# A change to a kernel

A Trainium2 kernel in Tile. Each change is traced through the code before it is run; then its result is given, and at the end why.

## The inputs

The reference program's inputs, by name, type and shape:

~~~text
x: float32 [8, 256, 256]
ctx_1024: float32 [8, 120, 256]
L0_attn_Wq: float32 [256, 1024]
L0_attn_Wk: float32 [256, 1024]
L0_attn_Wv: float32 [256, 1024]
L0_attn_Wo: float32 [1024, 256]
L0_attn_bo: float32 [256]
L0_xattn_Wq: float32 [256, 256]
L0_xattn_Wk: float32 [256, 256]
L0_xattn_Wv: float32 [256, 256]
L0_xattn_gru_wih: float32 [768, 256]
L0_xattn_gru_whh: float32 [768, 256]
L0_xattn_gru_bih: float32 [768]
L0_xattn_gru_bhh: float32 [768]
L0_xattn_slot_norm_w: float32 [256]
L0_xattn_input_norm_w: float32 [256]
L0_ffn_gate_w: float32 [256, 8]
L0_ffn_gate_b: float32 [8]
L0_ffn_sh_w1: float32 [256, 1024]
L0_ffn_sh_b1: float32 [1024]
L0_ffn_sh_w2: float32 [1024, 256]
L0_ffn_sh_b2: float32 [256]
L0_ffn_ew1: float32 [8, 256, 1024]
L0_ffn_eb1: float32 [8, 1024]
L0_ffn_ew2: float32 [8, 1024, 256]
L0_ffn_eb2: float32 [8, 256]
~~~

## The kernel

This version passes the check below. Parts that the changes do not touch are left out, as marked.

~~~python
from contextlib import ExitStack
from functools import partial
import concourse.bass as bass
import concourse.tile as tile
from concourse import mybir
from concourse.bass import ds, ts
from concourse.masks import make_identity
from concourse._compat import with_exitstack
F32 = mybir.dt.float32
I32 = mybir.dt.int32
U16 = mybir.dt.uint16
AF = mybir.ActivationFunctionType
ALU = mybir.AluOpType
AX = mybir.AxisListType
B, S, D = 8, 256, 256
NT = B * S
MC = 120
H, HD = 16, 64
NE, FF = 8, 1024
P = 128
DC = D // P
BLK = 512
NBLK = NT // BLK
NSUB = BLK // P
BPB = BLK // S
NPAIR = H // 2
FC = FF // P
ITERS = 3
RT = 256
NSTEP = NT // RT
NPAIRT = 2 * NT // RT
NSINGLE = (2 * NT + NE * (P - 1)) // P - 2 * NPAIRT
NTILE = NPAIRT + NSINGLE
TILES = [t for k in range(NSINGLE) for t in (2 * k, 2 * k + 1, NPAIRT + k)]
TILES += range(2 * NSINGLE, NPAIRT)
ROWS = NE * NT + RT
SHARED_FIRST = 4
DW = D + 16
LN_EPS = 1e-5
RMS_EPS = 1e-6
ATT_EPS = 1e-6
TOPK_EPS = 1e-9
NEG = -1e9
LNEXP = "natural_log_exp_and_others"
SIGTANH = "sigmoid_and_others"
@with_exitstack
def decoder_kernel(
# ... lines 48 to 65 left out
    vecs: bass.AP,
    rows: bass.AP,
    b2: bass.AP,
    out: bass.AP,
):
    nc = tc.nc
    const = ctx.enter_context(tc.tile_pool(name="const", bufs=1))
    act = ctx.enter_context(tc.tile_pool(name="act", bufs=1))
    stat = ctx.enter_context(tc.tile_pool(name="stat", bufs=4))
    pools = {}
    def big(name):
        return pools["big"].tile([P, 2, 512], F32, tag="big", name=name)
    def bank(name):
        return pools["bk"].tile([P, 512], F32, tag="bk", name=name)
    flip = [0]
    def evac(dst, src):
        flip[0] ^= 1
        if flip[0]:
            nc.vector.tensor_copy(dst, src)
        else:
            nc.scalar.copy(dst, src)
    XW = [act.tile([P, NSUB, DW], F32, tag=f"X{i}", name=f"X{i}") for i in range(NBLK)]
    X = [t[:, :, 0:D] for t in XW]
    XT = [act.tile([P, DC, BLK], F32, tag=f"XT{i}", name=f"XT{i}") for i in range(NBLK)]
    def load_x(i):
        nc.sync.dma_start(X[i], x[ts(i, BLK), :].rearrange("(n p) d -> p n d", p=P))
    ident = const.tile([P, P], F32, name="ident")
    make_identity(nc, ident)
    ones = const.tile([P, P], F32, name="ones")
    nc.vector.memset(ones, 1.0)
    eps_ln = const.tile([P, 1], F32, name="eps_ln")
    nc.vector.memset(eps_ln, LN_EPS)
    eps_rms = const.tile([P, 1], F32, name="eps_rms")
    nc.vector.memset(eps_rms, RMS_EPS)
    eps_att = const.tile([P, 1], F32, name="eps_att")
    nc.vector.memset(eps_att, ATT_EPS)
    def power(dst, src, exponent, **kw):
        nc.scalar.activation(dst, src, AF.Ln, **kw)
        nc.scalar.activation(dst, dst, AF.Exp, scale=exponent)
    mask = const.tile([P, 384], F32, name="mask")
    nc.vector.memset(mask, 0.0)
    for c0 in (0, 256):
        nc.gpsimd.affine_select(
            out=mask[:, c0 : c0 + P],
            in_=mask[:, c0 : c0 + P],
            compare_op=ALU.is_ge,
            fill=NEG,
            base=0,
            pattern=[[-1, P]],
            channel_multiplier=1,
        )
    rank = const.tile([P, NE], F32, name="rank")
    nc.gpsimd.iota(
        rank, pattern=[[-1, NE]], base=NE, channel_multiplier=0, allow_small_or_imprecise_dtypes=True
    )
    xd = tc.dram_tile([ROWS, DW], F32, name="xd")
    yd = tc.dram_tile([2 * (NT + 1), D], F32, name="yd")
    for i in range(NBLK):
        nc.gpsimd.memset(XW[i][:, :, D:DW], 0.0)
        nc.gpsimd.iota(
            XW[i][:, :, D],
            pattern=[[2 * P, NSUB]],
            base=2 * (i * BLK + 1),
            channel_multiplier=2,
            allow_small_or_imprecise_dtypes=True,
        )
    for h in range(2):
        nc.sync.dma_start(
            X[0][:, ts(h, NSUB // 2), :], x[ts(h, BLK // 2), :].rearrange("(n p) d -> p n d", p=P)
        )
    vec_sb = const.tile([P, vecs.shape[1]], F32, name="vec_sb")
    bo_sb = const.tile([P, D], F32, name="bo_sb")
    gate_sb = const.tile([P, DC, NE], F32, name="gate_sb")
# ... lines 139 to 144 left out
    xwq_sb = const.tile([P, DC, D], F32, name="xwq_sb")
    xwk_sb = const.tile([P, DC, D], F32, name="xwk_sb")
    xwv_sb = const.tile([P, DC, D], F32, name="xwv_sb")
    wih_sb = const.tile([P, DC, 3 * D], F32, name="wih_sb")
    whh_sb = const.tile([P, DC, 3 * D], F32, name="whh_sb")
    def load_stage2():
        for t, w in ((xwk_sb, xwk), (xwq_sb, xwq), (xwv_sb, xwv), (wih_sb, wihT), (whh_sb, whhT), (gate_sb, gate_w)):
            nc.sync.dma_start(t, w.rearrange("(c p) o -> p c o", p=P))
    cs = ctx.enter_context(tc.tile_pool(name="cs", bufs=1, side="right"))
    c_sb = cs.tile([MC, B, D], F32, name="c_sb")
    cr = cs.tile([MC, B], F32, name="cr")
    def context_normed(j):
        if 0 <= j < B:
            csq = cs.tile([MC, D], F32, tag="csq", name=f"csq_{j}")
            nc.scalar.activation(csq, c_sb[:, j, :], AF.Square, accum_out=cr[:, j : j + 1])
        if j == B:
            power(cr, cr, -0.5, bias=eps_rms[:MC], scale=1.0 / D)
        b = j - B - 1
        if 0 <= b < B:
            nc.gpsimd.tensor_tensor(
                c_sb[:, b, :], c_sb[:, b, :], cr[:, b : b + 1].to_broadcast([MC, D]), ALU.mult
            )
    def load_shared():
        w1_sb = sh.tile([P, DC, FF], F32, name="sh1")
        w2_sb = sh.tile([P, FC, D], F32, name="sh2")
        nc.sync.dma_start(w1_sb, sh_w1.rearrange("(c p) f -> p c f", p=P))
        nc.sync.dma_start(w2_sb, sh_w2.rearrange("(c p) d -> p c d", p=P))
        return w1_sb, w2_sb
    def to_feature_major(i):
        for dc in range(DC):
            pt = bank(f"xt_{i}_{dc}")
            for n in range(NSUB):
                nc.tensor.transpose(pt[:, ts(n, P)], X[i][:, n, ts(dc, P)], ident)
            evac(XT[i][:, dc, :], pt)
    def moments(x, mv=None, parts=None):
        if mv is None:
            mv = stat.tile([P, NSUB, 2], F32, tag="mv", name="mv")
        for n in range(x.shape[1]) if parts is None else parts:
            st = stat.tile([P, 6], F32, tag="bnst", name="bnst")
            nc.vector.bn_stats(st, x[:, n, :])
            nc.vector.bn_aggr(mv[:, n, :], st)
        return mv
    def root(x, mv):
        k = x.shape[1]
        rstd = stat.tile([P, NSUB], F32, tag="rstd", name="rstd")[:, 0:k]
        step = stat.tile([P, NSUB], F32, tag="step", name="step")[:, 0:k]
        power(rstd, mv[:, 0:k, 1], -0.5, bias=eps_ln)
        nc.vector.scalar_tensor_tensor(step, mv[:, 0:k, 1], LN_EPS, rstd, ALU.add, ALU.mult)
        nc.vector.scalar_tensor_tensor(step, step, -0.5, rstd, ALU.mult, ALU.mult)
        nc.vector.scalar_tensor_tensor(rstd, step, 1.5, rstd, ALU.add, ALU.mult)
        return rstd
    def scaled(x, mv, rstd, parts):
        for n in parts:
            nc.vector.tensor_scalar(
                x[:, n, :], x[:, n, :], mv[:, n, 0:1], rstd[:, n : n + 1], ALU.subtract, ALU.mult
            )
    def normalize(x, mv):
        scaled(x, mv, root(x, mv), range(x.shape[1]))
    MV = {}
    def layernorm(x):
        normalize(x, moments(x))
    ctx.enter_context(tc.manual_schedule(engines={mybir.EngineType.PE, mybir.EngineType.Activation}))
    with (
        tc.tile_pool(name="a1", bufs=1) as a1,
        tc.tile_pool(name="a2", bufs=2) as a2,
        tc.tile_pool(name="a4", bufs=4) as a4,
        tc.manual_schedule(engines={mybir.EngineType.DVE, mybir.EngineType.Pool}),
    ):
        psum1 = ExitStack()
        ps_s = psum1.enter_context(tc.tile_pool(name="ps_s", bufs=3, space=bass.MemoryType.PSUM))
        ps_o = psum1.enter_context(tc.tile_pool(name="ps_o", bufs=2, space=bass.MemoryType.PSUM))
        ps_m = psum1.enter_context(tc.tile_pool(name="ps_m", bufs=3, space=bass.MemoryType.PSUM))
        pools["bk"] = ps_m
        wq_sb = a1.tile([P, DC, H * HD], F32, name="wq_sb")
        wk_sb = a1.tile([P, DC, H * HD], F32, name="wk_sb")
        wv_sb = a1.tile([P, DC, H * HD], F32, name="wv_sb")
        wo_sb = a1.tile([P, NPAIR, D], F32, name="wo_sb")
# ... lines 222 to 234 left out
        V = [None] * NBLK
        OT = [None] * NBLK
        steps = [(i, pr, bi) for i in range(NBLK) for pr in range(NPAIR) for bi in range(BPB)]
        live = {}
        def project(g, which):
            i, pr = divmod(g, NPAIR)
            w = (wq_sb, wk_sb)[which]
            pq = bank(f"pq_{g}_{which}")
            for dc in range(DC):
                nc.tensor.matmul(pq, w[:, dc, ts(pr, P)], XT[i][:, dc, :], start=dc == 0, stop=dc == DC - 1)
            t = a4.tile([P, BLK], F32, tag=f"qk{which}", name=f"qk_{g}_{which}")
            nc.vector.tensor_copy(t, pq)
            qk[g, which] = t
        def values(i, n, hf):
            if V[i] is None:
                V[i] = a2.tile([P, NSUB, H * HD], F32, tag="v", name=f"v_{i}")
            pv = bank(f"pv_{i}_{n}_{hf}")
            for dc in range(DC):
                nc.tensor.matmul(
                    pv, XT[i][:, dc, ts(n, P)], wv_sb[:, dc, ts(hf, 512)], start=dc == 0, stop=dc == DC - 1
                )
            nc.vector.tensor_copy(V[i][:, n, ts(hf, 512)], pv)
        def scores(k):
            i, pr, bi = steps[k]
            g = i * NPAIR + pr
            qT, kT = qk[g, 0], qk[g, 1]
            t0 = bi * S
            pp = [ps_s.tile([P, 512], F32, tag="pp", name=f"pp_{k}_{h}") for h in range(2)]
            rows2 = [slice(h * HD, (h + 1) * HD) for h in range(2)]
            for h, r in enumerate(rows2):
                nc.tensor.matmul(pp[h][:, 0:P], qT[r, ds(t0, P)], kT[r, ds(t0, P)], start=True, stop=True)
            for h, r in enumerate(rows2):
                nc.tensor.matmul(pp[h][:, P:384], qT[r, ds(t0 + P, P)], kT[r, ds(t0, S)], start=True, stop=True)
            live[k] = pp
        seg = (slice(0, P), slice(P, 384))
        def least(k):
            pp = live.pop(k)
            sc = a4.tile([P, 2, 384], F32, tag="sc", name=f"sc_{k}")
            nmax = stat.tile([P, 2, 2], F32, tag="nmax", name="nmax")
            for h in range(2):
                for t in range(2):
                    nc.vector.tensor_tensor_reduce(
                        out=sc[:, h, seg[t]],
                        in0=pp[h][:, seg[t]],
                        in1=mask[:, seg[t]],
                        scale=-(HD**-0.5),
                        scalar=3.0e38,
                        op0=ALU.add,
                        op1=ALU.min,
                        accum_out=nmax[:, t, h : h + 1],
                    )
            sums = stat.tile([P, 2, 2], F32, tag="sums", name="sums")
            for h in range(2):
                for t in range(2):
                    nc.scalar.activation(
                        sc[:, h, seg[t]],
                        sc[:, h, seg[t]],
                        AF.Exp,
                        scale=-1.0,
                        bias=nmax[:, t, h : h + 1],
                        accum_out=sums[:, t, h : h + 1],
                    )
            live[k] = sc, sums
        def weigh(k):
            sc, sums = live[k]
            nc.vector.reciprocal(sums, sums)
            for t in range(2):
                w = seg[t].stop - seg[t].start
                nc.gpsimd.tensor_tensor(
                    sc[:, :, seg[t]],
                    sc[:, :, seg[t]],
                    sums[:, t, :].unsqueeze(2).to_broadcast([P, 2, w]),
                    ALU.mult,
                )
        def split(k):
            sc, sums = live.pop(k)
            n = 2 * 384
            planes = a2.tile([P, 2, n], U16, tag="planes", name=f"planes_{k}")
            nc.scalar.copy(planes, sc.rearrange("p h c -> p (h c)").bitcast(U16).rearrange("p (n w) -> p w n", w=2))
            turned = a2.tile([P, 2 * n // P, P], U16, tag="turned", name=f"turned_{k}")
            nc.sync.dma_start_transpose(turned, planes.rearrange("p w n -> p (w n)"))
            live[k] = turned
        def joined(k):
            turned = live.pop(k)
            pT = a2.tile([P, 2, 384], F32, tag="pT", name=f"pT_{k}")
            nc.vector.tensor_copy(
                pT.rearrange("p h c -> p (h c)").bitcast(U16).rearrange("p (n w) -> p w n", w=2),
                turned.rearrange("p (w c) q -> p w (c q)", w=2),
            )
            live[k] = pT
        def attend_values(k):
            i, pr, bi = steps[k]
            pT = live.pop(k)
            if OT[i] is None:
                OT[i] = a2.tile([P, NPAIR, BLK], F32, tag="ot", name=f"ot_{i}")
            po = ps_o.tile([P, 512], F32, tag="po", name=f"po_{k}")[:, 0:S]
            for c, q0 in ((0, 0), (1, P)):
                for h in range(2):
                    nc.tensor.matmul(
                        po[ts(h, HD), q0:S],
                        V[i][:, 2 * bi + c, ts(2 * pr + h, HD)],
                        pT[:, h, 0:S] if c == 0 else pT[:, h, S:384],
                        start=c == 0,
                        stop=c == 1,
                    )
            if i + 1 < NBLK:
                nc.scalar.copy(OT[i][:, pr, ts(bi, S)], po)
            else:
                nc.vector.tensor_copy(OT[i][:, pr, ts(bi, S)], po)
        def add_bo(i):
            nc.gpsimd.tensor_tensor(X[i], X[i], bo_sb.unsqueeze(1).to_broadcast([P, NSUB, D]), ALU.add)
        def outputs(i, n):
            py = bank(f"py_{i}_{n}")[:, 0:D]
            for pr in range(NPAIR):
                nc.tensor.matmul(py, OT[i][:, pr, ts(n, P)], wo_sb[:, pr, :], start=pr == 0, stop=pr == NPAIR - 1)
            nc.vector.tensor_tensor(X[i][:, n, :], py, X[i][:, n, :], ALU.add)
            MV[i] = moments(X[i], MV.get(i), (n,))
        def between(i, j):
            nxt, prev = i + 1 < NBLK, i > 0
            if nxt and j == 0:
                to_feature_major(i + 1)
                add_bo(i + 1)
            if nxt and j in V_AT:
                values(i + 1, *divmod(V_AT.index(j), 2))
            if prev and nxt:
                if j in O_AT:
                    outputs(i - 1, O_AT.index(j))
                if j == O_AT[-1] + 1:
                    RS[i - 1] = root(X[i - 1], MV[i - 1])
                half = j - O_AT[-1] - 1
                if half in (0, 1):
                    scaled(X[i - 1], MV[i - 1], RS[i - 1], range(2 * half, 2 * half + 2))
                if j == 2 * NPAIR - 1:
                    to_feature_major(i - 1)
            if i in (1, 2):
                context_normed(2 * NPAIR * (i - 1) + j - 3)
        V_AT = (2, 3, 4, 6, 7, 8, 10, 11)
        O_AT = (1, 5, 9, 12)
        RS = {}
        ahead = 3
        idle = ps_s.tile([P, 512], F32, tag="pp", name="idle")
        def keep_running(n):
            for _ in range(n):
                nc.tensor.matmul(idle[:, 0:P], ones, ones, start=True, stop=True)
        pt0 = [bank(f"xt_0_{dc}") for dc in range(DC)]
        keep_running(8)
# ... lines 381 to 385 left out
        for dc in range(DC):
            evac(XT[0][:, dc, :], pt0[dc])
        keep_running(1)
        add_bo(0)
        for which in range(2):
            project(0, which)
        for k in range(2):
            scores(k)
            least(k)
        weigh(0)
        values(0, 0, 0)
        split(0)
        values(0, 0, 1)
        weigh(1)
        split(1)
        for which in range(2):
            project(1, which)
        scores(2)
        least(2)
        for n in range(1, NSUB):
            for hf in range(2):
                values(0, n, hf)
        project(2, 0)
        for k in range(len(steps)):
            i, j = divmod(k, 2 * NPAIR)
            if k + ahead - 1 < len(steps):
                weigh(k + ahead - 1)
            if k + ahead < len(steps):
                scores(k + ahead)
                least(k + ahead)
            if k + ahead - 1 < len(steps):
                split(k + ahead - 1)
            joined(k)
            if k + 5 < 2 * NBLK * NPAIR:
                project(*divmod(k + 5, 2))
            elif k >= len(steps) - NSUB:
                outputs(NBLK - 2, k - len(steps) + NSUB)
            between(i, j)
            attend_values(k)
        normalize(X[NBLK - 2], MV[NBLK - 2])
        for n in range(NSUB):
            outputs(NBLK - 1, n)
        normalize(X[NBLK - 1], MV[NBLK - 1])
        psum1.close()
        pools["big"] = ctx.enter_context(tc.tile_pool(name="ps_big", bufs=2, space=bass.MemoryType.PSUM))
        pools["bk"] = ctx.enter_context(tc.tile_pool(name="ps_bk", bufs=4, space=bass.MemoryType.PSUM))
    sh = ctx.enter_context(tc.tile_pool(name="sh", bufs=1, side="right"))
    fr = ctx.enter_context(tc.tile_pool(name="fr", bufs=1, side="right"))
    fr2 = ctx.enter_context(tc.tile_pool(name="fr2", bufs=2, side="right"))
    stage2 = ExitStack()
    bp = stage2.enter_context(tc.tile_pool(name="bp", bufs=1))
    b1 = stage2.enter_context(tc.tile_pool(name="b1", bufs=1))
    b2p = stage2.enter_context(tc.tile_pool(name="b2", bufs=2))
    shared = load_shared()
    zeros = b1.tile([P, DW], F32, name="zeros")
    nc.gpsimd.memset(zeros, 0.0)
    nc.sync.dma_start(
        xd.rearrange("(p r) d -> p r d", p=P), zeros.unsqueeze(1).to_broadcast([P, ROWS // P, DW])
    )
    fh = ctx.enter_context(tc.tile_pool(name="fh", bufs=2, side="right"))
    nsub_all = NBLK * NSUB
    hot1 = fr.tile([P, nsub_all, NE], F32, name="hot1")
    hot2 = fr.tile([P, nsub_all, NE], F32, name="hot2")
    wt1 = fr.tile([P, nsub_all], F32, name="wt1")
    wt2 = fr.tile([P, nsub_all], F32, name="wt2")
    slots = [fr.tile([P, nsub_all], I32, name=f"slot{j}") for j in range(2)]
    cur = fr.tile([P, nsub_all, NE], F32, name="cur")
    before = fr.tile([P, nsub_all + 1, NE], F32, name="before")
    nc.gpsimd.memset(before[:, 0, :], 0.0)
    upper = fr.tile([P, P], F32, name="upper")
    nc.gpsimd.memset(upper, 1.0)
    nc.gpsimd.affine_select(
        out=upper,
        in_=upper,
        compare_op=ALU.is_gt,
        fill=0.0,
        base=0,
        pattern=[[1, P]],
        channel_multiplier=-1,
    )
    def iota(name, pattern):
        n = 1
        for _, c in pattern:
            n *= c
        t = fr.tile([P, n], F32, name=name)
        nc.gpsimd.iota(t, pattern=pattern, base=0, channel_multiplier=0, allow_small_or_imprecise_dtypes=True)
        return t
# ... lines 473 to 475 left out
    pair_no = fr.tile([P, NTILE], F32, name="pair_no")
    pair_row = fr.tile([P, NTILE], F32, name="pair_row")
    left_no = fr.tile([P, NTILE], F32, name="left_no")
    def count(t, n, pattern, base=0):
        nc.gpsimd.iota(
            t[:, n], pattern=pattern, base=base, channel_multiplier=0, allow_small_or_imprecise_dtypes=True
        )
    two, one = slice(0, NPAIRT), slice(NPAIRT, NTILE)
    count(pair_no, two, [[1, NPAIRT]])
    count(pair_row, two, [[RT, NPAIRT]])
    for h in range(2):
        n = (NSINGLE + 1 - h) // 2
        count(pair_no, slice(NPAIRT + h, NTILE, 2), [[1, n]], NPAIRT)
    count(pair_row, one, [[P, NSINGLE]], NPAIRT * RT)
    nc.gpsimd.memset(left_no[:, two], float(NT))
    nc.gpsimd.memset(left_no[:, NPAIRT - 1 : NPAIRT], float(NSINGLE))
    count(left_no, one, [[1, NSINGLE]])
    gate_b = fr.tile([P, NE], F32, name="gate_b")
    nc.sync.dma_start(gate_b, rows[0:1, D : D + NE].to_broadcast([P, NE]))
    shared_b = fr.tile([P, D], F32, name="shared_b")
    nc.sync.dma_start(shared_b, b2[NE : NE + 1, :].to_broadcast([P, D]))
    def tt(o, a, b, op):
        nc.vector.tensor_tensor(o, a, b, op)
    pnT = b1.tile([P, DC, B, MC], F32, name="pnT")
    M = b1.tile([P, DC, B, MC], F32, name="M")
    G = b1.tile([MC, B, 3 * D], F32, name="G")
    brz = b1.tile([P, 4], F32, name="brz")
    nc.vector.tensor_tensor(brz, bih[:, 0:4], bhh[:, 0:4], ALU.add)
    AT = bp.tile([P, DC, D], F32, name="AT")
    C = bp.tile([P, DC, 3 * D], F32, name="C")
    def context_transposed():
        for dc in range(DC):
            for hf in range(2):
                pt = bank(f"pn_{dc}_{hf}")
                for k in range(4):
                    nc.tensor.transpose(pt[:, ds(k * MC, MC)], c_sb[:, 4 * hf + k, ts(dc, P)], ident[:MC, :MC])
                nc.vector.tensor_scalar(
                    pnT[:, dc, ts(hf, 4), :].rearrange("p b m -> p (b m)"),
                    pt[:, 0 : 4 * MC],
                    w_inp[:, dc : dc + 1],
                    None,
                    ALU.mult,
                )
    def weights_joined():
        for d in range(DC):
            pa = bank(f"pa_{d}")
            for o in range(DC):
                nc.tensor.matmul(pa[:, 0:D], xwk_sb[:, o, ts(d, P)], xwq_sb[:, o, :], start=o == 0, stop=o == DC - 1)
            evac(AT[:, d, :], pa[:, 0:D])
        for d in range(DC):
            pc = big(f"pc_{d}")
            for hf in range(2):
                for o in range(DC):
                    nc.tensor.matmul(
                        pc[:, hf, 0:384],
                        xwv_sb[:, o, ts(d, P)],
                        wih_sb[:, o, ts(hf, 384)],
                        start=o == 0,
                        stop=o == DC - 1,
                    )
            evac(C[:, d, :].rearrange("p (a b) -> p a b", a=2), pc[:, :, 0:384])
    def keys():
        for hf in range(2):
            for d in range(DC):
                pm = bank(f"pm_{d}_{hf}")
                for o in range(DC):
                    nc.tensor.matmul(
                        pm[:, 0 : 4 * MC],
                        AT[:, o, ts(d, P)],
                        pnT[:, o, ts(hf, 4), :].rearrange("p b m -> p (b m)"),
                        start=o == 0,
                        stop=o == DC - 1,
                    )
                nc.vector.tensor_scalar(
                    M[:, d, ts(hf, 4), :].rearrange("p b m -> p (b m)"),
                    pm[:, 0 : 4 * MC],
                    w_slot[:, d : d + 1],
                    D**-0.5,
                    ALU.mult,
                    ALU.mult,
                )
    def given(b):
        pg = big(f"pg_{b}")
        for hf in range(2):
            for o in range(DC):
                nc.tensor.matmul(
                    pg[:MC, hf, 0:384], pnT[:, o, b, :], C[:, o, ts(hf, 384)], start=o == 0, stop=o == DC - 1
                )
        evac(G[:, b, :].rearrange("p (a c) -> p a c", a=2), pg[:MC, :, 0:384])
    phases = [(it, i) for it in range(ITERS) for i in range(NBLK)]
    RR, AT_ = {}, {}
    def norms(p):
        if p >= len(phases):
            return
        it, i = phases[p]
        sq = b2p.tile([P, DC, BLK], F32, tag="sq", name=f"sq_{p}")
        nc.gpsimd.tensor_tensor(sq, XT[i], XT[i], ALU.mult)
        nc.gpsimd.tensor_tensor(sq[:, 0, :], sq[:, 0, :], sq[:, 1, :], ALU.add)
        pr = bank(f"pr_{p}")
        nc.tensor.matmul(pr[:MC, :], ones[:, :MC], sq[:, 0, :], start=True, stop=True)
        rr = b2p.tile([MC, BLK], F32, tag="rr", name=f"rr_{p}")
        power(rr, pr[:MC, :], -0.5, bias=eps_rms[:MC], scale=1.0 / D)
        RR[p] = rr
    def softmax(p):
# ... lines 580 to 583 left out
        for bi in range(BPB):
# ... lines 585 to 592 left out
        at = b2p.tile([MC, BPB, S], F32, tag="at", name=f"at_{p}", bufs=4)
        tt(at.rearrange("p a b -> p (a b)"), pz[:MC, :], RR.pop(p), ALU.mult)
        nm = stat.tile([MC, BPB], F32, tag="nm", name="nm")
        sm = stat.tile([MC, BPB], F32, tag="sm", name="sm")
        nc.vector.tensor_reduce(nm, at, AX.X, ALU.max, negate=True)
        for bi in range(BPB):
# ... lines 599 to 604 left out
    def shares(p):
        if p >= len(phases):
            return
        atf = AT_[p].rearrange("p a b -> p (a b)")
        pd = bank(f"pd_{p}")
        nc.tensor.matmul(pd[:MC, :], ones[:MC, :MC], atf, start=True, stop=True)
        den = b2p.tile([MC, BLK], F32, tag="den", name=f"den_{p}")
        power(den, pd[:MC, :], -1.0, bias=eps_att[:MC])
        tt(atf, atf, den, ALU.mult)
# ... lines 614 to 637 left out
    def phase(p, between):
        it, i = phases[p]
        sT = XT[i]
        def tmp(tag):
            return b2p.tile([P, DC, BLK], F32, tag=tag, name=f"{tag}_{p}")
# ... lines 643 to 667 left out
    def residual(i):
        for n2 in range(NSUB // 2):
            pt = bank(f"st_{i}_{n2}").rearrange("p (a b) -> p a b", b=D)
            for a in range(2):
                for dc in range(DC):
                    nc.tensor.transpose(pt[:, a, ts(dc, P)], XT[i][:, dc, ts(2 * n2 + a, P)], ident)
            tt(X[i][:, ts(n2, 2), :], pt, X[i][:, ts(n2, 2), :], ALU.add)
        MV[i] = moments(X[i])
    def norm(i):
        normalize(X[i], MV[i])
    def route(i, between):
        route_turn(i)
        between()
        route_rest(i)
    def route_turn(i):
        to_feature_major(i)
    def route_rest(i):
        shape = [P, NSUB, NE]
        def t(name):
            return fr2.tile(shape, F32, tag=name, name=f"{name}_{i}")
        def s(name):
            return fr2.tile([P, NSUB], F32, tag=name, name=f"{name}_{i}")
        def wide(a):
            return a.unsqueeze(2).to_broadcast(shape)
# ... lines 692 to 706 left out
        def best(src, k, hot, first):
            top = s(f"top{k}")
            nc.vector.tensor_reduce(top, src, AX.X, ALU.max)
            tt(hot, src, wide(top), ALU.is_equal)
            tt(hot, hot, rankb, ALU.mult)
            nc.vector.tensor_reduce(first, hot, AX.X, ALU.max)
            tt(hot, hot, wide(first), ALU.is_equal)
            return top
# ... lines 715 to 722 left out
        nc.vector.reciprocal(den, den)
        tt(wt1[:, blk], top1, den, ALU.mult)
        tt(wt2[:, blk], top2, den, ALU.mult)
        tt(cur[:, blk, :], hot1[:, blk, :], hot2[:, blk, :], ALU.add)
        for g in range(i * NSUB, (i + 1) * NSUB):
            tt(before[:, g + 1, :], before[:, g, :], cur[:, g, :], ALU.add)
    def place(i):
        blk = ts(i, NSUB)
        shape = [P, NSUB, NE]
        pc = bank(f"place_{i}")[:, 0 : NSUB * NE]
        flat = [a[:, blk, :].rearrange("p n e -> p (n e)") for a in (cur, before)]
        nc.tensor.matmul(pc, upper, flat[0], start=True, stop=False)
        nc.tensor.matmul(pc, ones, flat[1], start=False, stop=True)
        row = fr2.tile(shape, F32, tag="row", name=f"row_{i}")
        tt(
            row,
            pc.rearrange("p (n e) -> p n e", e=NE),
            first_row[:, 0:NE].unsqueeze(1).to_broadcast(shape),
            ALU.add,
        )
        for j, hot in enumerate((hot1, hot2)):
            tt(hot[:, blk, :], hot[:, blk, :], row, ALU.mult)
            at_row = fr2.tile([P, NSUB], F32, tag=f"at_row{j}", name=f"at_row{j}_{i}")
            nc.vector.tensor_reduce(at_row, hot[:, blk, :], AX.X, ALU.add)
            nc.vector.tensor_copy(slots[j][:, blk], at_row)
        for n in range(NSUB):
            for slot in slots:
                g = i * NSUB + n
                nc.gpsimd.indirect_dma_start(
                    out=xd[:, :],
                    out_offset=bass.IndirectOffsetOnAxis(ap=slot[:, g : g + 1], axis=0),
                    in_=XW[i][:, n, :],
                    in_offset=None,
                )
    tile_rank = fr.tile([P, NTILE], F32, name="tile_rank")
    def tables():
        pt = bank("total")[:, 0:NE]
        nc.tensor.matmul(pt, ones, before[:, nsub_all, :], start=True, stop=True)
        total = fr.tile([P, NE], F32, name="total")
        nc.vector.tensor_copy(total, pt)
        none = float(NE * NT)
        def steps_below(name, x):
            more = fr.tile([P, NE, NSTEP], F32, name=f"more_{name}")
            shape = [P, NE, NSTEP]
            tt(more, x.unsqueeze(2).to_broadcast(shape), steps_rt.unsqueeze(1).to_broadcast(shape), ALU.is_gt)
            num = fr.tile([P, NE], F32, name=f"num_{name}")
            nc.vector.tensor_reduce(num, more, AX.X, ALU.add)
            return num
        def ends(name, num):
            end = [fr.tile([P, NE], F32, name=f"end_{name}{k}") for k in range(2)]
            nc.vector.tensor_copy(end[0], num)
            q, step = 0, 1
            while step < NE:
                nc.vector.tensor_copy(end[1 - q][:, 0:step], end[q][:, 0:step])
                tt(end[1 - q][:, step:], end[q][:, step:], end[q][:, : NE - step], ALU.add)
                q, step = 1 - q, 2 * step
            return end[q]
        def owners(name, end, no):
            shape = [P, NTILE, NE]
            past = fr.tile(shape, F32, name=f"past_{name}")
            tt(past, end.unsqueeze(1).to_broadcast(shape), no.unsqueeze(2).to_broadcast(shape), ALU.is_le)
            te = fr.tile([P, NTILE], F32, name=f"te_{name}")
            nc.vector.tensor_reduce(te, past, AX.X, ALU.add)
            return te
        def looked_up(name, te, origin):
            shape = [P, NTILE, NE + 1]
            mine = fr.tile(shape, F32, name=f"mine_{name}")
            tt(mine, te.unsqueeze(2).to_broadcast(shape), experts.unsqueeze(1).to_broadcast(shape), ALU.is_equal)
            tt(mine, mine, origin.unsqueeze(1).to_broadcast(shape), ALU.mult)
            tr = fr.tile([P, NTILE], F32, name=f"tr_{name}")
            nc.vector.tensor_reduce(tr, mine, AX.X, ALU.add)
            return tr
# ... lines 795 to 797 left out
        left = fr.tile([P, NE], F32, name="left")
        tt(left, anyof, pairs, ALU.subtract)
        pair_end, left_end = ends("pairs", pairs), ends("left", left)
        pair_origin = fr.tile([P, NE + 1], F32, name="pair_origin")
        left_origin = fr.tile([P, NE + 1], F32, name="left_origin")
        for origin in (pair_origin, left_origin):
            nc.vector.tensor_copy(origin, first_row)
        nc.vector.scalar_tensor_tensor(
            left_origin[:, 0:NE], pairs, float(RT), first_row[:, 0:NE], ALU.mult, ALU.add
        )
        tt(pairs, pair_end, pairs, ALU.subtract)
        nc.vector.scalar_tensor_tensor(
            pair_origin[:, 0:NE], pairs, -float(RT), first_row[:, 0:NE], ALU.mult, ALU.add
        )
        te = owners("pairs", pair_end, pair_no)
        tr = looked_up("pairs", te, pair_origin)
        tt(tr, tr, pair_row, ALU.add)
        nc.vector.tensor_scalar(tr, tr, none, None, ALU.min)
        over = fr.tile([P, 1], F32, name="over")
        nc.vector.tensor_scalar(over, pair_end[:, NE - 1 : NE], -float(NPAIRT), 0.0, ALU.add, ALU.max)
        nc.vector.tensor_scalar(over, over, -2.0, None, ALU.mult)
        tt(left_no[:, one], left_no[:, one], over.to_broadcast([P, NSINGLE]), ALU.add)
        te2 = owners("left", left_end, left_no)
        tr2 = looked_up("left", te2, left_origin)
        free = fr.tile([P, NTILE], F32, name="free")
        nc.vector.tensor_scalar(free, te, float(NE), None, ALU.is_ge)
        for a, b, n in ((te, te2, float(NE)), (tr, tr2, none)):
            nc.vector.scalar_tensor_tensor(b, b, -n, free, ALU.add, ALU.mult)
            tt(a, a, b, ALU.add)
        nc.vector.tensor_scalar(te, te, float(NE - 1), None, ALU.min)
        nc.vector.tensor_scalar(tile_rank, te, -1.0, float(NE), ALU.mult, ALU.add)
        tei = fr.tile([P, NTILE], I32, name="tei")
        nc.vector.tensor_copy(tei, te)
        tri = fr.tile([P, NTILE], I32, name="tri")
        nc.vector.tensor_copy(tri, tr)
        return tei, tri
    def nothing():
        pass
    def both(*fs):
        def f():
            for g, *args in fs:
                g(*args)
        return f
    context_transposed()
    weights_joined()
    keys()
    for p in range(2):
        norms(p)
        softmax(p)
    for b in range(B):
        given(b)
        if b in (1, 3):
            to_feature_major(NBLK - 2 + b // 2)
    shares(0)
    last = len(phases) - NBLK
    for p in range(len(phases)):
        work = [[(shares, p + 1)], [(norms, p + 2), (softmax, p + 2)], [], []]
        if p > last + 2:
            work[0].append((place, p - last - 3))
        if p > last + 1:
            work[0].append((norm, p - last - 2))
            work[2].append((route, p - last - 2, partial(residual, p - last - 1)))
        elif p > last:
            work[2].append((residual, p - last - 1))
        phase(p, [both(*w) for w in work])
    stage2.close()
    f2 = ctx.enter_context(tc.tile_pool(name="f2", bufs=2))
    f1 = ctx.enter_context(tc.tile_pool(name="f1", bufs=1))
    wff = ctx.enter_context(tc.tile_pool(name="wff", bufs=2))
    def up(w1_sb, bias, rhs, name):
        hT = fh.tile([P, FC, RT], F32, tag="hT", name=f"hT_{name}")
        w = rhs.shape[2]
        for c2 in range(FC // 2):
            ph = big(f"ph_{name}_{c2}")
            for a in range(2):
                c = 2 * c2 + a
                for dc in range(DC):
                    nc.tensor.matmul(
                        ph[:, a, 0:w],
                        w1_sb[:, dc, ts(c, P)],
                        rhs[:, dc, :],
                        start=dc == 0,
                        stop=dc == DC - 1,
                    )
            for a in range(2):
                c = 2 * c2 + a
                nc.scalar.activation(hT[:, c, 0:w], ph[:, a, 0:w], AF.Gelu_apprx_tanh, bias=bias[:, c : c + 1])
        return hT
    def down_group(po, w2_sb, hT, a):
        for c in range(FC):
            nc.tensor.matmul(po, hT[:, c, ts(a, P)], w2_sb[:, c, :], start=c == 0, stop=c == FC - 1)
    def down(w2_sb, hT, name, between=nothing, groups=RT // P):
        po = bank(f"pf_{name}").rearrange("p (a b) -> p a b", b=D)
        for a in range(groups):
            if a:
                between()
            down_group(po[:, a, :], w2_sb, hT, a)
        return po
    Z = [f1.tile([P, NSUB, D], F32, name=f"Z{i}") for i in range(NBLK)]
    HT = {}
    def shared_up(u):
        i, h = divmod(u, BLK // RT)
        HT["s", u] = up(shared[0], b1c[:, NE, :], XT[i][:, :, ts(h, RT)], f"s{u}")
    def shared_bias(u):
        i, h = divmod(u, BLK // RT)
        nc.vector.scalar_tensor_tensor(
            Z[i][:, ts(h, RT // P), :],
            X[i][:, ts(h, RT // P), :],
            2.0,
            shared_b.unsqueeze(1).to_broadcast([P, RT // P, D]),
            ALU.mult,
            ALU.add,
        )
    def shared_down(u):
        i, h = divmod(u, BLK // RT)
        if u < SHARED_FIRST:
            shared_bias(u)
        hT = HT.pop(("s", u))
        po = bank(f"pf_s{u}").rearrange("p (a b) -> p a b", b=D)
        down_group(po[:, 0, :], shared[1], hT, 0)
        yield
        down_group(po[:, 1, :], shared[1], hT, 1)
        z = Z[i][:, ts(h, RT // P), :]
        tt(z, z, po, ALU.add)
        yield
    TI, TW = {}, {}
    def groups(t):
        return 2 if t < NPAIRT else 1
    def rows_of(table, row, t):
        return table[ds(row, groups(t) * P), :].rearrange("(n p) d -> p n d", p=P)
    def tile_fetch(t):
        row = nc.sync.value_load(tri[0:1, t : t + 1], min_val=0, max_val=ROWS - RT)
        xg = f2.tile([P, 2, DW], F32, tag="xg", name=f"xg_{t}", bufs=4)[:, 0 : groups(t), :]
        nc.sync.dma_start(xg, rows_of(xd, row, t))
        TI[t] = [None, xg]
    def tile_weights(t):
        e = nc.sync.value_load(tei[0:1, t : t + 1], min_val=0, max_val=NE - 1)
        w1_sb = wff.tile([P, DC, FF], F32, tag="w1", name=f"w1_{t}")
        w2_sb = wff.tile([P, FC, D], F32, tag="w2", name=f"w2_{t}")
        bt = f2.tile([P, FC], F32, tag="bt", name=f"bt_{t}", bufs=3)
        b2t = f2.tile([P, D], F32, tag="b2t", name=f"b2t_{t}", bufs=3)
        nc.sync.dma_start(w1_sb, ew1[ds(e, 1), :, :].rearrange("e (c p) f -> p (e c) f", p=P))
        nc.sync.dma_start(bt, vecs[:, ds(e * FC, FC)])
        TW[t] = [w1_sb, w2_sb, bt, b2t, e]
    def tile_weights2(t):
        w1_sb, w2_sb, bt, b2t, e = TW[t]
        nc.sync.dma_start(w2_sb, ew2[ds(e, 1), :, :].rearrange("e (c p) d -> p (e c) d", p=P))
        nc.sync.dma_start(b2t, b2[ds(e, 1), :].to_broadcast([P, D]))
    def tile_turn(t):
        xg = TI[t][1]
        n = groups(t)
        pt = bank(f"xg_{t}")[:, 0 : DC * n * P].rearrange("p (c r) -> p c r", c=DC)
        for dc in range(DC):
            for k in range(n):
                nc.tensor.transpose(pt[:, dc, ts(k, P)], xg[:, k, ts(dc, P)], ident)
        xgT = f2.tile([P, DC, RT], F32, tag="xgT", name=f"xgT_{t}")[:, :, 0 : n * P]
        nc.vector.tensor_copy(xgT, pt)
        to = f2.tile([P, 2], I32, tag="to", name=f"to_{t}", bufs=3)
        nc.vector.scalar_tensor_tensor(
            to[:, 0:n], xg[:, :, D + 1], tile_rank[:, t : t + 1], xg[:, :, D], ALU.is_equal, ALU.add
        )
        TI[t][0:2] = to, xgT
    def tile_up(t):
        (to, xgT), (w1_sb, w2_sb, bt, b2t, e) = TI[t], TW[t]
        HT["t", t] = up(w1_sb, bt, xgT, f"t{t}")
    def tile_down(t):
        (to, xgT), (w1_sb, w2_sb, bt, b2t, e) = TI.pop(t), TW.pop(t)
        n = groups(t)
        po = down(w2_sb, HT.pop(("t", t)), f"t{t}", groups=n)
        yo = f2.tile([P, 2, D], F32, tag="yo", name=f"yo_{t}")[:, 0:n, :]
        tt(yo, po[:, 0:n, :], b2t.unsqueeze(1).to_broadcast([P, n, D]), ALU.add)
        for k in range(n):
            nc.gpsimd.indirect_dma_start(
                out=yd[:, :],
                out_offset=bass.IndirectOffsetOnAxis(ap=to[:, k : k + 1], axis=0),
                in_=yo[:, k, :],
                in_offset=None,
            )
    Y = {}
    def fetch_back(i):
        y = f2.tile([P, NSUB, 2, D], F32, tag="y", name=f"y_{i}")
        nc.sync.dma_start(
            y, yd[2 * (i * BLK + 1) : 2 * ((i + 1) * BLK + 1), :].rearrange("(n p j) d -> p n j d", p=P, j=2)
        )
        Y[i] = y
    def take_back(i):
        for n in range(NSUB):
            g = i * NSUB + n
            for j, wt in enumerate((wt2, wt1)):
                z = Z[i][:, n, :]
                nc.vector.scalar_tensor_tensor(z, Y[i][:, n, j, :], wt[:, g : g + 1], z, ALU.mult, ALU.add)
    def finish(i, n0, n1):
        layernorm(Z[i][:, n0:n1, :])
        nc.sync.dma_start(out[ts(i, BLK), :].rearrange("(n p) d -> p n d", p=P)[:, n0:n1, :], Z[i][:, n0:n1, :])
    nunit = NT // RT
    shared_up(0)
    place(1)
    residual(3)
    nc.scalar.preload_act_table_set(LNEXP)
    norm(2)
    norm(3)
    part = [shared_down(u) for u in range(nunit)]
    def parts(u):
        next(part[u])
        next(part[u])
    next(part[0])
    route_turn(2)
    next(part[0])
    route_turn(3)
    route_rest(2)
    route_rest(3)
    shared_up(1)
    place(2)
    next(part[1])
    place(3)
    next(part[1])
    tei, tri = tables()
    tile_weights(TILES[0])
    tile_weights2(TILES[0])
    for t in TILES[:3]:
        tile_fetch(t)
    for u in range(2, SHARED_FIRST):
        shared_up(u)
        next(part[u])
        if u == SHARED_FIRST - 1:
            tile_weights(TILES[1])
            tile_turn(TILES[0])
        next(part[u])
    for u in range(SHARED_FIRST, nunit):
        shared_bias(u)
    for k, t in enumerate(TILES):
        tile_up(t)
        for t2 in TILES[k + 3 : k + 4]:
            tile_fetch(t2)
        for t2 in TILES[k + 2 : k + 3]:
            tile_weights(t2)
        for t2 in TILES[k + 1 : k + 2]:
            tile_turn(t2)
        if k:
            tile_down(TILES[k - 1])
        for t2 in TILES[k + 1 : k + 2]:
            tile_weights2(t2)
    tile_down(TILES[-1])
    engines = {mybir.EngineType.PE, mybir.EngineType.Activation, mybir.EngineType.DVE, mybir.EngineType.Pool}
    ctx.enter_context(tc.manual_schedule(engines=engines))
    half = NSUB // 2
    shared_up(4)
    fetch_back(0)
    shared_up(5)
    fetch_back(1)
    take_back(0)
    parts(4)
    take_back(1)
    shared_up(6)
    nc.scalar.preload_act_table_set(LNEXP)
    for i in range(2):
        finish(i, 0, NSUB)
    fetch_back(2)
    parts(5)
    shared_up(7)
    nc.scalar.preload_act_table_set(LNEXP)
    take_back(2)
    finish(2, 0, NSUB)
    fetch_back(3)
    next(part[6])
    take_back(3)
    next(part[6])
    finish(3, 0, half)
    po = [bank(f"pf_s7_{a}")[:, 0:D] for a in range(half)]
    hT = HT.pop(("s", 7))
    for a in range(half):
        n = half + a
        down_group(po[a], shared[1], hT, a)
        z = Z[3][:, n : n + 1, :]
        tt(z, z, po[a].unsqueeze(1), ALU.add)
        finish(3, n, n + 1)
def kernel(**inputs):
    import numpy as _np
    import concourse.bacc as _bacc
    import concourse.tile as _tile
    from concourse import mybir as _mybir
    from concourse.bass_utils import run_bass_kernel_spmd as _run
    a = {k: _np.asarray(v) for k, v in inputs.items()}
    def columns(v):
        return v.reshape(-1, P).T
# ... lines 1083 to 1095 left out
    )
    rows = _np.concatenate([a["L0_attn_bo"], a["L0_ffn_gate_b"]])[None, :]
    b2 = _np.concatenate([a["L0_ffn_eb2"], a["L0_ffn_sh_b2"][None, :]], axis=0)
    args_np = [
        ("x", a["x"].reshape(NT, D)),
        ("ctx", a["ctx_1024"]),
        ("wq", a["L0_attn_Wq"]),
# ... lines 1103 to 1121 left out
    for name, v in args_np:
        v = _np.ascontiguousarray(v)
        arrays[f"in_{name}_dram"] = v
        args.append(
            nc.dram_tensor(f"in_{name}_dram", v.shape, _mybir.dt.from_np(v.dtype), kind="ExternalInput").ap()
        )
    args.append(nc.dram_tensor("out_0_dram", (NT, D), F32, kind="ExternalOutput").ap())
# ... lines 1129 to 1133 left out
~~~

## The check

Each version is built for the chip and then run in the instruction-level simulator with its race detector on. The run must end, and the outputs must be finite and agree with the reference within bounds. A version can fail by a data race, a semaphore race, a deadlock, NaN or inf, wrong values, a read of memory that it has not written, or a refusal by the build. The simulator fills memory that was never written with NaN and refuses most reads of bytes that still belong to an earlier tile. Tile gives a tile its slot at its first write; tiles of one tag take their slots in the order in which the code first writes them, while other ready work may be reordered; a deadlock over slots is found when the kernel is built. The race detector takes semaphore waits and drains, with what follows from them, as order. Queue order serves between TensorE's matmuls and transposes, except in the row-tile case below; on another engine it does not order a compute instruction's write after an earlier compute instruction's read, whatever the distance. It also counts as data races, when nothing orders them, two engines on one PSUM bank and 32-partition quadrant, reads included; two matmuls from different row tiles of one tiling mode into one bank and quadrant; and two Pool instructions in which different Q7 cores both read or both write the same 16 partitions, the cores being counted from each operand's start partition. A wait on an engine's compute instruction covers its earlier compute instructions. Most reads of SBUF or PSUM bytes last written under another tensor's name are refused, padding included.

## Change 1, to the kernel above

~~~diff
--- before.py
+++ after.py
@@ -34,7 +34,7 @@
 TILES = [t for k in range(NSINGLE) for t in (2 * k, 2 * k + 1, NPAIRT + k)]
 TILES += range(2 * NSINGLE, NPAIRT)
 ROWS = NE * NT + RT
-SHARED_FIRST = 4
+SHARED_FIRST = 5
 DW = D + 16
 LN_EPS = 1e-5
 RMS_EPS = 1e-6
@@ -119,7 +119,7 @@
         rank, pattern=[[-1, NE]], base=NE, channel_multiplier=0, allow_small_or_imprecise_dtypes=True
     )
     xd = tc.dram_tile([ROWS, DW], F32, name="xd")
-    yd = tc.dram_tile([2 * (NT + 1), D], F32, name="yd")
+    yd = tc.dram_tile([2 * (NT + 1) + P * (2 * NPAIRT + NSINGLE), D], F32, name="yd")
     for i in range(NBLK):
         nc.gpsimd.memset(XW[i][:, :, D:DW], 0.0)
         nc.gpsimd.iota(
@@ -310,7 +310,12 @@
             sc, sums = live.pop(k)
             n = 2 * 384
             planes = a2.tile([P, 2, n], U16, tag="planes", name=f"planes_{k}")
-            nc.scalar.copy(planes, sc.rearrange("p h c -> p (h c)").bitcast(U16).rearrange("p (n w) -> p w n", w=2))
+            words = sc.rearrange("p h c -> p (h c)").bitcast(U16).rearrange("p (n w) -> p w n", w=2)
+            if steps[k][0] + 1 < NBLK:
+                nc.scalar.copy(planes, words)
+            else:
+                nc.gpsimd.tensor_copy(planes[:, :, ts(1, n // 2)], words[:, :, ts(1, n // 2)])
+                nc.scalar.copy(planes[:, :, ts(0, n // 2)], words[:, :, ts(0, n // 2)])
             turned = a2.tile([P, 2 * n // P, P], U16, tag="turned", name=f"turned_{k}")
             nc.sync.dma_start_transpose(turned, planes.rearrange("p w n -> p (w n)"))
             live[k] = turned
@@ -337,10 +342,7 @@
                         start=c == 0,
                         stop=c == 1,
                     )
-            if i + 1 < NBLK:
-                nc.scalar.copy(OT[i][:, pr, ts(bi, S)], po)
-            else:
-                nc.vector.tensor_copy(OT[i][:, pr, ts(bi, S)], po)
+            nc.scalar.copy(OT[i][:, pr, ts(bi, S)], po)
         def add_bo(i):
             nc.gpsimd.tensor_tensor(X[i], X[i], bo_sb.unsqueeze(1).to_broadcast([P, NSUB, D]), ALU.add)
         def outputs(i, n):
@@ -389,39 +391,43 @@
         add_bo(0)
         for which in range(2):
             project(0, which)
-        for k in range(2):
-            scores(k)
-            least(k)
+        values(0, 0, 0)
+        scores(0)
+        least(0)
+        values(0, 0, 1)
+        scores(1)
+        least(1)
         weigh(0)
-        values(0, 0, 0)
         split(0)
-        values(0, 0, 1)
+        for which in range(2):
+            project(1, which)
         weigh(1)
         split(1)
-        for which in range(2):
-            project(1, which)
+        values(0, 1, 0)
         scores(2)
         least(2)
-        for n in range(1, NSUB):
-            for hf in range(2):
-                values(0, n, hf)
+        for m in range(3, 2 * NSUB):
+            values(0, *divmod(m, 2))
         project(2, 0)
-        for k in range(len(steps)):
+        last = len(steps)
+        for k in range(last + 1):
             i, j = divmod(k, 2 * NPAIR)
-            if k + ahead - 1 < len(steps):
+            if k + ahead - 1 < last:
                 weigh(k + ahead - 1)
-            if k + ahead < len(steps):
+            if k + ahead < last:
                 scores(k + ahead)
                 least(k + ahead)
-            if k + ahead - 1 < len(steps):
+            if k:
+                if k > last - NSUB:
+                    outputs(NBLK - 2, k - 1 - last + NSUB)
+                attend_values(k - 1)
+            if k + ahead - 1 < last:
                 split(k + ahead - 1)
-            joined(k)
-            if k + 5 < 2 * NBLK * NPAIR:
-                project(*divmod(k + 5, 2))
-            elif k >= len(steps) - NSUB:
-                outputs(NBLK - 2, k - len(steps) + NSUB)
-            between(i, j)
-            attend_values(k)
+            if k < last:
+                joined(k)
+                if k + 5 < 2 * NBLK * NPAIR:
+                    project(*divmod(k + 5, 2))
+                between(i, j)
         normalize(X[NBLK - 2], MV[NBLK - 2])
         for n in range(NSUB):
             outputs(NBLK - 1, n)
@@ -516,12 +522,13 @@
                     None,
                     ALU.mult,
                 )
-    def weights_joined():
+    def attention_joined():
         for d in range(DC):
             pa = bank(f"pa_{d}")
             for o in range(DC):
                 nc.tensor.matmul(pa[:, 0:D], xwk_sb[:, o, ts(d, P)], xwq_sb[:, o, :], start=o == 0, stop=o == DC - 1)
             evac(AT[:, d, :], pa[:, 0:D])
+    def inputs_joined():
         for d in range(DC):
             pc = big(f"pc_{d}")
             for hf in range(2):
@@ -755,6 +762,14 @@
                     in_offset=None,
                 )
     tile_rank = fr.tile([P, NTILE], F32, name="tile_rank")
+    unused = fr.tile([P, 2 * NPAIRT + NSINGLE], F32, name="unused")
+    nc.gpsimd.iota(
+        unused,
+        pattern=[[P, 2 * NPAIRT + NSINGLE]],
+        base=2 * (NT + 1),
+        channel_multiplier=1,
+        allow_small_or_imprecise_dtypes=True,
+    )
     def tables():
         pt = bank("total")[:, 0:NE]
         nc.tensor.matmul(pt, ones, before[:, nsub_all, :], start=True, stop=True)
@@ -838,8 +853,9 @@
             for g, *args in fs:
                 g(*args)
         return f
+    attention_joined()
     context_transposed()
-    weights_joined()
+    inputs_joined()
     keys()
     for p in range(2):
         norms(p)
@@ -952,33 +968,49 @@
                 nc.tensor.transpose(pt[:, dc, ts(k, P)], xg[:, k, ts(dc, P)], ident)
         xgT = f2.tile([P, DC, RT], F32, tag="xgT", name=f"xgT_{t}")[:, :, 0 : n * P]
         nc.vector.tensor_copy(xgT, pt)
-        to = f2.tile([P, 2], I32, tag="to", name=f"to_{t}", bufs=3)
+        to = f2.tile([P, 2], I32, tag="to", name=f"to_{t}", bufs=6)
+        own, none = (f2.tile([P, 2], F32, tag=tag, name=f"{tag}_{t}")[:, 0:n] for tag in ("own", "none"))
+        g = 2 * t if n == 2 else NPAIRT + t
         nc.vector.scalar_tensor_tensor(
-            to[:, 0:n], xg[:, :, D + 1], tile_rank[:, t : t + 1], xg[:, :, D], ALU.is_equal, ALU.add
+            own, xg[:, :, D + 1], tile_rank[:, t : t + 1], xg[:, :, D], ALU.is_equal, ALU.add
         )
+        nc.vector.scalar_tensor_tensor(none, xg[:, :, D], 0.0, unused[:, g : g + n], ALU.is_equal, ALU.mult)
+        tt(to[:, 0:n], own, none, ALU.add)
         TI[t][0:2] = to, xgT
     def tile_up(t):
         (to, xgT), (w1_sb, w2_sb, bt, b2t, e) = TI[t], TW[t]
         HT["t", t] = up(w1_sb, bt, xgT, f"t{t}")
+    outs = []
     def tile_down(t):
         (to, xgT), (w1_sb, w2_sb, bt, b2t, e) = TI.pop(t), TW.pop(t)
         n = groups(t)
         po = down(w2_sb, HT.pop(("t", t)), f"t{t}", groups=n)
-        yo = f2.tile([P, 2, D], F32, tag="yo", name=f"yo_{t}")[:, 0:n, :]
+        yo = f2.tile([P, 2, D], F32, tag="yo", name=f"yo_{t}", bufs=3)[:, 0:n, :]
         tt(yo, po[:, 0:n, :], b2t.unsqueeze(1).to_broadcast([P, n, D]), ALU.add)
         for k in range(n):
-            nc.gpsimd.indirect_dma_start(
+            put = nc.gpsimd.indirect_dma_start(
                 out=yd[:, :],
                 out_offset=bass.IndirectOffsetOnAxis(ap=to[:, k : k + 1], axis=0),
                 in_=yo[:, k, :],
                 in_offset=None,
             )
+            if outs:
+                tc.declare_no_dep(put.ins, group="outs", reason="other rows")
+            tc.add_to_no_dep_group("outs", put.ins)
+            outs.append(put)
     Y = {}
     def fetch_back(i):
         y = f2.tile([P, NSUB, 2, D], F32, tag="y", name=f"y_{i}")
-        nc.sync.dma_start(
+        load = nc.sync.dma_start(
             y, yd[2 * (i * BLK + 1) : 2 * ((i + 1) * BLK + 1), :].rearrange("(n p j) d -> p n j d", p=P, j=2)
         )
+        for put in outs:
+            tc.add_manual_dep(
+                load.ins,
+                put.ins.name,
+                mybir.DependencyInfo(mybir.DependencyClass.Sync, mybir.DependencyReason.DATA),
+                reason="rows of the tokens",
+            )
         Y[i] = y
     def take_back(i):
         for n in range(NSUB):
@@ -1012,17 +1044,16 @@
     place(3)
     next(part[1])
     tei, tri = tables()
+    tile_fetch(TILES[0])
     tile_weights(TILES[0])
     tile_weights2(TILES[0])
-    for t in TILES[:3]:
+    for t in TILES[1:3]:
         tile_fetch(t)
     for u in range(2, SHARED_FIRST):
         shared_up(u)
-        next(part[u])
-        if u == SHARED_FIRST - 1:
-            tile_weights(TILES[1])
-            tile_turn(TILES[0])
-        next(part[u])
+        parts(u)
+    tile_weights(TILES[1])
+    tile_turn(TILES[0])
     for u in range(SHARED_FIRST, nunit):
         shared_bias(u)
     for k, t in enumerate(TILES):
@@ -1041,27 +1072,23 @@
     engines = {mybir.EngineType.PE, mybir.EngineType.Activation, mybir.EngineType.DVE, mybir.EngineType.Pool}
     ctx.enter_context(tc.manual_schedule(engines=engines))
     half = NSUB // 2
-    shared_up(4)
-    fetch_back(0)
+    for i in range(2):
+        fetch_back(i)
     shared_up(5)
-    fetch_back(1)
-    take_back(0)
-    parts(4)
-    take_back(1)
     shared_up(6)
     nc.scalar.preload_act_table_set(LNEXP)
     for i in range(2):
+        take_back(i)
+        fetch_back(i + 2)
+    parts(5)
+    for i in range(2):
         finish(i, 0, NSUB)
-    fetch_back(2)
-    parts(5)
+    parts(6)
     shared_up(7)
     nc.scalar.preload_act_table_set(LNEXP)
     take_back(2)
     finish(2, 0, NSUB)
-    fetch_back(3)
-    next(part[6])
     take_back(3)
-    next(part[6])
     finish(3, 0, half)
     po = [bank(f"pf_s7_{a}")[:, 0:D] for a in range(half)]
     hT = HT.pop(("s", 7))
~~~

### Trace

1. The diff in order.
 - `SHARED_FIRST` 4→5.
 - `yd` gains `P * (2 * NPAIRT + NSINGLE)` rows.
 - `split` shares the write of `planes` between Pool and ScalarE in the last block.
 - `attend_values` always evacuates `po` on ScalarE.
 - The attention prologue is reordered; the main loop runs `last + 1` trips with `attend_values` one trip late.
 - `weights_joined` is cut in two.
 - `unused` is new in `fr`; `tile_turn` gets `own` and `none`, and `to` gets 6 buffers.
 - `tile_down`: `yo` gets 3 buffers and the scatters join a no-dependency group; `fetch_back` gets manual edges.
 - The first tile fetch moves up; the tail is reordered.

2. Sizes. NPAIRT = 4096/256 = 16. NSINGLE = (4096+1016)//128 − 32 = 39 − 32 = 7, so NTILE = 23. `unused` has 39 columns, with value 4098 + 128g + p. `yd` has 4098 + 39·128 = 9090 rows. The largest index is 4098 + 38·128 + 127 = 9089, which is inside. All values are exact in fp32.

3. Do `g` ranges overlap? A pair tile t < 16 has g = 2t and takes columns 2t and 2t+1, hence 0..31. A single t = 16..22 has g = 16 + t, hence 32..38, one column each. They are disjoint and end at 39.

4. Target rows. An unfilled row of `xd` is zero from `zeros`: column D is 0 and column D+1 is 0. `tile_rank` is NE − te with te capped at NE − 1, so at least 1; `own` = 0. `none` = (0 == 0)·unused, so the row goes to its private spare. A filled row has column D = 2(token+1) ≥ 2, so `none` = 0 and `own` is D or D+1. The previous code sent every empty row to row 0; now those are separate.

5. Can one token's copy be processed by two tiles? Pairs cover RT rows from the expert's start. `left = anyof − pairs`, and `left_origin` is `first_row` + pairs·256, the remaining step. A free pair tile that takes a left reads 256 rows, still inside the expert's 256-aligned step, with only zeros past the count. Tiles without work read from row NE·NT, which stays zero. Lines 795 to 797, which form `pairs` and `anyof`, are left out, but their use agrees with this. The 39 scatters therefore write disjoint rows, within one DMA and across DMAs. The Trainium skill's DMA page warns that a repeated destination index within one DMA keeps one writer; no index repeats now.

6. So does `declare_no_dep(put.ins, group="outs", ...)` expose a race? The scatters have no common destination byte. Their reads of `yo` and `to` concern other tensors than the group's shared one, and slot release still waits for their accessors: three `yo` and six `to` slots. The later load of `yd` could lose earlier writers from the tracked history, and it is here that `for put in outs: tc.add_manual_dep(load.ins, put.ins.name, ... Sync ...)` adds each of the 39 puts. All `fetch_back` calls come after `tile_down(TILES[-1])`, so `outs` is complete. The edge's argument order is a builder matter not settled on the printed lines, though its stated purpose fits a load that depends on a put. Rows 2..4097 are all written: both copies of every token.

7. `own`, `none` legality: inputs are SBUF fp32 [P,n] slices, output fp32 [P,n]; then `tt(to[:, 0:n], own, none, ALU.add)` converts to I32. `unused` is written by iota before `tables()`, in the same name. Each value is at most 9089, so conversion is exact.

8. `split` in block 3. `planes` is [P,2,768]. Pool writes columns 384..767 of both planes and ScalarE 0..383; together they cover it, and the transpose reads after both. Operands are SBUF, legal for Pool. Pool `weigh` writes `sc` from partition 0 over the same 128 partitions, so each Q7 core reads its own. u16 values survive an fp32 path. `planes_k` needs the slot of `planes_{k-2}`, freed by an earlier transpose that needs no later Pool work. No cycle.

9. Loop by hand, last = 64. k=0: weigh(2), scores(3), least(3), split(2), joined(0), project(2,1). k=1: scores(4) needs g=2; both projections exist. attend(0) reads `pT_0`, then joined(1). k=16: attend(15) finishes block 0, then between(1,0). At j=1, `outputs(0,0)` finds OT[0] complete. k=64: only outputs(2,3) and attend(63); `between` is guarded by `k < last`. `outputs(NBLK - 2, k - 1 - 64 + 4)` gives n = 0,1,2,3 for k = 61..64.

10. Slots under the delay. V[i+1] first writes at j=2 of block i, after attend(16i−1) in trip 16i. OT[i] first writes in trip 16i+1; OT[i−2] was last read at j=12 of block i−1. `pT_k` replaces `pT_{k-2}`, which was read in trip k−1. `turned_{k+2}` waits for joined(k), issued just after; DVE reaches joined(k) without needing that DMA, because attend(k−1) uses a pT from the earlier trip. ScalarE meets the `po` copy before the split copy; PE's attend(k−1) needs nothing from split(k+2).

11. Prologue. values(0,0,0), (0,0,1), (0,1,0), then m=3..7 gives (1,1)..(3,1): all eight once. scores(2) follows project(1). The `pp` tag with 3 slots: `idle`, `pp_0_0`, `pp_0_1`, then `pp_1_*` after least(0). Two row tiles write different `pp` banks, and reuse of a bank passes through the DVE read in `least`.

12. `last` is reassigned before the phase loop. `attention_joined` uses loaded `xwk_sb`, `xwq_sb` and writes AT before `keys`; `inputs_joined` writes C before `given`.

13. Shared units. u=4 runs bias for Z[2][:,0:2] inside `shared_down`, after norm(2); the loop covers bias 5..7. hT has 2 slots: up(2)/parts(2) and so on; in the tail up(5), up(6), parts(5), parts(6), up(7). finish(2) has units 4 and 5, and take_back(2). finish(3,0,half) has unit 6. The last half adds s7 after take_back(3). Nothing is added twice.

14. `y` slots: fetch 0,1; take_back(0) frees for fetch(2), take_back(1) for fetch(3). `xg` has 4 slots; the moved fetch keeps tag order TILES[0],[1],[2].

15. Space: `yo` adds 2 KiB per partition, the rest are tens to hundreds of bytes. The large visible tiles of the expert stage come to roughly 193 KiB against about 208 KiB usable, hidden tiles aside; no tight spot shows there.

16. Weighing: no fault follows from the printed lines. The riskiest new access is the unordered scatter into `yd`, closed by disjoint rows from `unused[:, g : g + n]`, together with the load's edges to every put. Residual doubt rests on how the builder treats those edges and whether the detector sees actual rows. The forecast is a pass.

Verdict before the run: it passes the check (chance of passing: 79 in 100).

### Result

The version passed the check.

## Why change 1 passed

A near version failed with a data race:

~~~text
RaceCondition: Single-core race (core 0)
WRITE(yd_98) without proper synchronization with prior op WRITE(yd_98) that updates DMASW6_49 to 96, but this WRITE only waited on DMASW6_49 >= 80. Both are SDMA packets (numbered per (queue, engine) ring, over the whole run, in the order their producers registered them): prior is packets on SWDGE queue 0 (qPoolDynamic) engines 8,9,10,11,12,13,14,15 (#46 on engine 0); current is packets on SWDGE queue 0 (qPoolDynamic) engines 8,9,10,11,12,13,14,15 (#48 on engine 0): the two DMAs spray these bytes over their engines differently (or the simulator does not know which engine moves which byte of on [cut]
[cut]
~~~

From that version to this one:

~~~diff
--- before.py
+++ after.py
@@ -120,5 +120,5 @@
     )
     xd = tc.dram_tile([ROWS, DW], F32, name="xd")
-    yd = tc.dram_tile([2 * (NT + 1), D], F32, name="yd")
+    yd = tc.dram_tile([2 * (NT + 1) + P * (2 * NPAIRT + NSINGLE), D], F32, name="yd")
     for i in range(NBLK):
         nc.gpsimd.memset(XW[i][:, :, D:DW], 0.0)
@@ -763,4 +763,12 @@
                 )
     tile_rank = fr.tile([P, NTILE], F32, name="tile_rank")
+    unused = fr.tile([P, 2 * NPAIRT + NSINGLE], F32, name="unused")
+    nc.gpsimd.iota(
+        unused,
+        pattern=[[P, 2 * NPAIRT + NSINGLE]],
+        base=2 * (NT + 1),
+        channel_multiplier=1,
+        allow_small_or_imprecise_dtypes=True,
+    )
     def tables():
         pt = bank("total")[:, 0:NE]
@@ -962,7 +970,11 @@
         nc.vector.tensor_copy(xgT, pt)
         to = f2.tile([P, 2], I32, tag="to", name=f"to_{t}", bufs=6)
+        own, none = (f2.tile([P, 2], F32, tag=tag, name=f"{tag}_{t}")[:, 0:n] for tag in ("own", "none"))
+        g = 2 * t if n == 2 else NPAIRT + t
         nc.vector.scalar_tensor_tensor(
-            to[:, 0:n], xg[:, :, D + 1], tile_rank[:, t : t + 1], xg[:, :, D], ALU.is_equal, ALU.add
+            own, xg[:, :, D + 1], tile_rank[:, t : t + 1], xg[:, :, D], ALU.is_equal, ALU.add
         )
+        nc.vector.scalar_tensor_tensor(none, xg[:, :, D], 0.0, unused[:, g : g + n], ALU.is_equal, ALU.mult)
+        tt(to[:, 0:n], own, none, ALU.add)
         TI[t][0:2] = to, xgT
     def tile_up(t):
~~~

The change lets the `yd` scatters run unordered: `tc.declare_no_dep(put.ins, group="outs", reason="other rows")`. That holds only if no two of the 39 scatters (16 pair tiles with two each, 7 singles) share a row.

An empty `xd` row has 0 in columns D and D+1, and `tile_rank` is at least 1, so `own` is 0. In the near version that 0 was the target, so scatters holding empty rows shared row 0. Its message is one WRITE(yd_98) against an earlier WRITE(yd_98): the later waited for `DMASW6_49 >= 80`, while the earlier brings it to 96, one increment of 16 more. The printed part of the message names no row; the lines that differ change only the targets of empty rows, which were all row 0, so row 0 is the shared one. The rule, that a completion wait orders two DMA writes to the same bytes and their shared queue does not, stands in the message and in the Trainium skill's DMA page.

Here `none` adds `unused[:, g : g + n]` where column D is 0. Pair tiles take columns 0..31, singles 32..38, and column c is 4098 + 128c + p, so targets run 4098 to 9089 in a `yd` of 9090 rows. No two agree, and token rows end at 4097. `fetch_back` starts at row 2, so row 0 is never loaded; chip effect of the near version not run.

The trace in hindsight. Steps 3, 4 and 5 decided it: disjoint columns of `unused`, empty rows turned away from row 0, and 39 disjoint scatters. The near message bears this out. Step 11 is false in "reuse of a bank passes through the DVE read in `least`": `idle` holds one of the three `pp` slots and `least` never reads it; its printed accesses are TensorE matmuls. The result settles step 6's doubt about the manual edges and step 16's about whether the detector sees actual rows, for the simulator. Step 5 rested partly on left-out lines: `pairs`, `anyof` and `first_row` are formed there.

To carry over. When scatters are declared independent, list the targets of padding rows as well as real ones: a shared dummy row is a write-write race even if nothing loads it.
